# A change to a kernel

A Trainium2 kernel in Tile for eight cores. Each change is traced through the code before it is run; then its result is given, and at the end why.

## The inputs

From the reference program:

~~~python
kernel_name = 'mk_macaron_d1_jaxref_r4_291074'
~~~

The reference program's inputs, by name, type and shape, before any split over the cores:

~~~text
L0_attn_hidden_states: bfloat16 [2, 1024, 512]
L0_attn_W_in: bfloat16 [512, 4640]
L0_attn_b_in: bfloat16 [4640]
L0_attn_conv_w: bfloat16 [2560, 4]
L0_attn_conv_b: bfloat16 [2560]
L0_attn_A_log: bfloat16 [32]
L0_attn_D_param: bfloat16 [32]
L0_attn_dt_bias: bfloat16 [32]
L0_attn_norm_w: bfloat16 [2048]
L0_attn_W_out: bfloat16 [2048, 512]
L0_attn_b_out: bfloat16 [512]
L0_attn_mup_vector: bfloat16 [4640]
L0_ffn_gate_w: bfloat16 [8, 512]
L0_ffn_expert_w: bfloat16 [8, 512, 512]
L0_ffn_expert_b: bfloat16 [8, 512]
~~~

## The kernel

This version passes the check below.

~~~python
from concourse import bass, mybir
from concourse.libnrt import (
    PhysicalAddress,
    get_dma_mask_from_physical,
    logical_to_physical_core_id,
)
BF = mybir.dt.bfloat16
F32 = mybir.dt.float32
ACT = mybir.ActivationFunctionType
OP = mybir.AluOpType
EPS = 1e-5
E, D, H = 8, 512, 32
NZ, NX, NCH = 16, 20, 36
def input_shard_spec():
    return {"L0_attn_hidden_states": ("core_a", ("core_b", "hbm"), None)}
def _peer(arm, rank):
    logical = arm.logical - arm.logical % 8 + rank
    phys = logical_to_physical_core_id(logical, arm.node_id_4, trn_type="TRN2")
    return PhysicalAddress.from_phys(phys), get_dma_mask_from_physical(arm.pa.phys, phys)
def _mask_from(arm, rank):
    logical = arm.logical - arm.logical % 8 + rank
    phys = logical_to_physical_core_id(logical, arm.node_id_4, trn_type="TRN2")
    return get_dma_mask_from_physical(phys, arm.pa.phys)
def _bits(m):
    return bin(m).count("1")
def kernel(tc, ins, outs):
    with (
        tc.sbuf_pool(name="const", bufs=1) as cp,
        tc.sbuf_pool(name="big", bufs=1) as bp,
        tc.sbuf_pool(name="work", bufs=2) as wp,
        tc.psum_pool(name="ps", bufs=4) as pp,
    ):
        with tc.manual_schedule(engines={mybir.EngineType.PE}):
            _body(tc, ins, outs, cp, bp, wp, pp)
def _body(tc, ins, outs, cp, bp, wp, pp):
    nc = tc.nc
    out = outs[0]
    v, s, g, t = nc.vector, nc.scalar, nc.gpsimd, nc.tensor
    pid = nc.vector.partition_id()
    count = [0]
    def psum(shape, dt=F32, tag=None):
        if tag is None:
            tag = "my"[count[0] % 2]
            count[0] += 1
        return pp.tile(shape, dt, name="ps_" + tag, tag="ps_" + tag)
    q = nc.sync
    xin = cp.tile([128, 2, D], BF, name="xin")
    for c in range(2):
        q.dma_start(out=xin[:, c], in_=ins["L0_attn_hidden_states"][0, c * 128 : (c + 1) * 128])
    gw8 = cp.tile([8, D], BF, name="gw8")
    q.dma_start(out=gw8[:], in_=ins["L0_ffn_gate_w"][:, :])
    we = bp.tile([128, E, 4, D], BF, name="we")
    def load_expert(e):
        q.dma_start(out=we[:, e], in_=ins["L0_ffn_expert_w"][e].rearrange("(k p) o -> p k o", p=128))
    load_expert(0)
    load_expert(1)
    eb = cp.tile([8, D], BF, name="eb")
    q.dma_start(out=eb[:], in_=ins["L0_ffn_expert_b"][:, :])
    load_expert(2)
    load_expert(3)
    rows = cp.tile([128, 128], BF, name="rows")
    v.memset(rows[:], 0.0)
    ROW_B, ROW_M, ROW_CB, ROW_N = 0, 36, 72, 92
    q.dma_start(out=rows[0:36], in_=ins["L0_attn_b_in"][0:4608].rearrange("(r c) -> r c", c=128))
    q.dma_start(out=rows[36:72], in_=ins["L0_attn_mup_vector"][0:4608].rearrange("(r c) -> r c", c=128))
    q.dma_start(out=rows[72:92], in_=ins["L0_attn_conv_b"][:].rearrange("(r c) -> r c", c=128))
    q.dma_start(out=rows[92:108], in_=ins["L0_attn_norm_w"][:].rearrange("(r c) -> r c", c=128))
    cwr = cp.tile([NX, 128, 4], BF, name="cwr")
    q.dma_start(out=cwr[:], in_=ins["L0_attn_conv_w"][:, :].rearrange("(r c) k -> r c k", c=128))
    load_expert(4)
    load_expert(5)
    hb = cp.tile([128, 5, H], BF, name="hb")
    for i, src in enumerate(
        (
            ins["L0_attn_b_in"][4608:4640],
            ins["L0_attn_mup_vector"][4608:4640],
            ins["L0_attn_dt_bias"][:],
            ins["L0_attn_A_log"][:],
            ins["L0_attn_D_param"][:],
        )
    ):
        q.dma_start(out=hb[:, i], in_=src.partition_broadcast(128))
    load_expert(6)
    load_expert(7)
    w_in = ins["L0_attn_W_in"]
    wx = bp.tile([128, 4, 2592], BF, name="wx")
    for c0, c1 in ((2048, 2592), (0, 512), (512, 1024), (1024, 1536), (1536, 2048)):
        q.dma_start(out=wx[:, :, c0:c1], in_=w_in[:, 2048 + c0 : 2048 + c1].rearrange("(k p) c -> p k c", p=128))
    s.preload_act_table_set("natural_log_exp_and_others")
    gat = bp.tile([128, 7, 2, D], BF, name="gat")
    halo_in = cp.tile([3, D], BF, name="halo_in")
    st_in = bp.tile([128, 3, 512], BF, name="st_in")
    dec_in = cp.tile([128, 2, 8], F32, name="dec_in")
    ident = cp.tile([128, 128], BF, name="ident")
    g.memset(ident[:], 0.0)
    g.affine_select(ident[:], ident[:], [[-1, 128]], OP.not_equal, 1.0, base=0, channel_multiplier=1)
    onesb = cp.tile([128, 128], BF, name="onesb")
    g.memset(onesb[:], 1.0)
    epsc = cp.tile([128, 1], F32, name="epsc")
    g.memset(epsc[:], EPS)
    upper = cp.tile([128, 128], F32, name="upper")
    g.memset(upper[:], 1.0)
    g.affine_select(upper[:], upper[:], [[1, 128]], OP.is_ge, 0.0, base=0, channel_multiplier=-1)
    ones = cp.tile([128, 128], F32, name="ones")
    g.memset(ones[:], 1.0)
    causal = cp.tile([128, 128], BF, name="causal")
    g.memset(causal[:], 0.0)
    g.affine_select(causal[:], causal[:], [[1, 128]], OP.is_ge, -30000.0, base=0, channel_multiplier=-1)
    tri = cp.tile([128, 32], BF, name="tri")
    place = cp.tile([128, 224], BF, name="place")
    g.memset(place[:], 0.0)
    for i in range(4):
        P = slice(i * 32, i * 32 + 32)
        g.tensor_copy(tri[P], causal[P, P])
        g.tensor_copy(place[P, 96:128], ident[P, P])
    mean_w = cp.tile([128, 128], BF, name="mean_w")
    g.memset(mean_w[:], 1.0 / 256)
    sel = cp.tile([128, 128], BF, name="sel")
    g.memset(sel[:], 0.0)
    for i in range(4):
        g.memset(sel[i * 32 : i * 32 + 12, i * 32 : (i + 1) * 32], 1.0)
    flags = cp.tile([128, 8, 4], F32, name="flags")
    g.memset(flags[:], 0.0)
    fv = flags[:].rearrange("p (b k) d -> p b k d", b=2)
    g.memset(fv[:, :, 1:, 0], 1.0)
    for d in range(1, 4):
        g.memset(fv[:, :, : 4 - d, d], 1.0)
    lpre = bp.tile([128, 2, 8, 32], BF, name="lpre")
    rpre = bp.tile([128, 2, 8, 32], BF, name="rpre")
    g.memset(lpre[:], 1.0)
    g.memset(rpre[:], 1.0)
    g.memset(lpre[:, :, :, 27:32], 0.0)
    g.memset(rpre[:, :, :, 24:27], -30000.0)
    g.memset(rpre[:, :, :, 27:32], 0.0)
    for r in range(1, 4):
        for pre, sign in ((lpre, 1), (rpre, -1)):
            ap = pre[:].rearrange("p c g s -> p (c g) s")[:, :, 23 + r]
            g.affine_select(
                ap, ap, [[0, 16]], OP.is_ge, 0.0, base=-32 * r if sign > 0 else 32 * r - 1, channel_multiplier=sign
            )
    g.memset(gat[:], 0.0)
    cc_cm = tc.collective(
        replica_groups=[list(range(8))], shared_outs=[halo_in[:], st_in[:], gat[:], dec_in[:]], sems=7
    )
    cc = cc_cm.__enter__()
    idle = bp.tile([128, 512], BF, name="idle", tag="cfar")
    v.memset(idle[:], 0.0)
    pins = {"six": [], "silu": [], "late": []}
    stage = ["six"]
    def act6(*a, **k):
        i = s.activation(*a, **k)
        pins[stage[0]].append(i.ins)
        return i
    NOSYNC = mybir.DependencyInfo(mybir.DependencyClass.NoSync, mybir.DependencyReason.DATA)
    def table(name, earlier):
        load = s.preload_act_table_set(name)
        for i in earlier:
            tc.add_manual_dep(load.ins, i.name, NOSYNC, reason="table set")
        return load.ins
    def behind(load, ins_list):
        for i in ins_list:
            tc.add_manual_dep(i, load.name, NOSYNC, reason="table set")
    SYNC = mybir.DependencyInfo(mybir.DependencyClass.Sync, mybir.DependencyReason.DATA)
    normed, aggr, rstd, early, copied = [], [], [], [], []
    def layernorm(src, dst):
        with tc.high_priority():
            return _layernorm(src, dst)
    def centred(src, dst):
        with tc.high_priority():
            return _layernorm(src, dst, False)
    def _layernorm(src, dst, scaled=True):
        st = wp.tile([128, 6], F32, name="ln_st")
        i = v.bn_stats(st[:], src)
        if aggr:
            tc.add_manual_dep(i.ins, aggr[-1].ins.name, NOSYNC, reason="chunks in turn")
        mv = wp.tile([128, 2], F32, name="ln_mv")
        aggr.append(v.bn_aggr(mv[:], st[:]))
        if len(copied) == 1:
            tc.add_manual_dep(aggr[-1].ins, copied[0].ins.name, NOSYNC, reason="chunks in turn")
        if not scaled:
            aggr.append(v.tensor_scalar(dst, src, mv[:, 0:1], None, OP.subtract))
        ls = wp.tile([128, 1], F32, name="ln_ls")
        i = act6(ls[:], mv[:, 1:2], ACT.Ln, bias=epsc[:])
        for j in rstd[-1:] + (early if rstd else early[:1]):
            tc.add_manual_dep(i.ins, j.ins.name, NOSYNC, reason="chunks in turn")
        if rstd:
            early.clear()
        rs = wp.tile([128, 1], F32, name="ln_rs")
        rstd.append(act6(rs[:], ls[:], ACT.Exp, scale=-0.5))
        if scaled:
            normed.append(v.tensor_scalar(dst, src, mv[:, 0:1], rs[:], OP.subtract, OP.mult))
        return mv, rs
    def transpose4(dst, src, on_act=False):
        ps = psum([128, 4, 128], BF)
        for k in range(4):
            t.transpose(ps[:, k], src[:, k * 128 : (k + 1) * 128], ident[:])
        if on_act:
            early.append(act6(dst, ps[:], ACT.Copy))
        else:
            copied.append(v.tensor_copy(dst, ps[:]))
    def warm(n):
        for _ in range(n):
            ps = psum([128, 512])
            t.matmul(ps[:], idle[:, :128], idle[:], start=True, stop=True)
    class Moe:
        def __init__(self, c, src, first):
            self.c, self.src, self.first = c, src, first
            self.acc_in = src
            self.gx, self.gbc = gx[:, c], gbc[:, c]
            self.lt = None
        def raw(self):
            self.lt = wp.tile([128, 4, 128], BF, name="moe_lt", tag="bw")
            transpose4(self.lt[:], self.src, on_act=True)
        def inputs(self):
            xh = wp.tile([128, D], BF, name="moe_xh")
            self.mv, self.rs = centred(self.src, xh[:])
            self.hrs = wp.tile([128, 1], F32, name="moe_hrs")
            v.tensor_scalar(self.hrs[:], self.rs[:], 0.5, None, OP.mult)
            self.xh = xh
        def turn(self):
            self.xt = wp.tile([128, 4, 128], BF, name="moe_xt")
            with tc.high_priority():
                transpose4(self.xt[:], self.xh[:])
        def gates(self):
            with tc.high_priority():
                self._gates()
        def _gates(self):
            lt = self.lt or self.xt
            lg = psum([128, 8])
            for k in range(4):
                t.matmul(lg[:], lt[:, k], gwt[:, k], start=k == 0, stop=k == 3)
            if self.first:
                ls = wp.tile([128, 8], F32, name="moe_ls")
                nm = wp.tile([128, 1], F32, name="moe_nm")
                v.tensor_scalar(nm[:], self.mv[:, 0:1], -1.0, None, OP.mult)
                v.scalar_tensor_tensor(ls[:], sgw[:], nm[:], lg[:], OP.mult, OP.add)
            else:
                ls = lg
            top = wp.tile([128, 8], F32, name="moe_top")
            v.max(top[:], ls[:])
            neg = wp.tile([128, 1], F32, name="moe_neg")
            v.tensor_scalar(neg[:], top[:, 0:1], self.rs[:], -1.0, OP.mult, OP.mult)
            ex = wp.tile([128, 8], F32, name="moe_ex")
            act6(ex[:], ls[:], ACT.Exp, bias=neg[:], scale=self.rs[:])
            gt = wp.tile([128, 8], F32, name="moe_gt")
            sm = wp.tile([128, 1], F32, name="moe_sm")
            v.scalar_tensor_tensor(gt[:], ls[:], top[:, 1:2], ex[:], OP.is_ge, OP.mult, accum_out=sm[:])
            rc = wp.tile([128, 1], F32, name="moe_rc")
            v.reciprocal(rc[:], sm[:])
            self.gb = wp.tile([128, 2, 8], BF, name="moe_gb")
            v.tensor_scalar(self.gb[:, 1], gt[:], rc[:], self.hrs[:], OP.mult, OP.mult)
            self.last = v.tensor_scalar(self.gb[:, 0], gt[:], rc[:], 0.5, OP.mult, OP.mult)
            if self.first or self.c == 0:
                self.gt = wp.tile([128, 8], F32, name="moe_gf")
                v.tensor_scalar(self.gt[:], gt[:], rc[:], self.hrs[:], OP.mult, OP.mult)
        def rows(self):
            gp = psum([16, 128], BF)
            t.transpose(gp[:], self.gb[:].rearrange("p a e -> p (a e)"), ident[:])
            self.gtt = wp.tile([16, 128], BF, name="moe_gtt")
            act6(self.gtt[:], gp[:], ACT.Copy)
        def spread(self, es, pool=()):
            n = len(es)
            ps = psum([128, n, 128])
            for j, e in enumerate(es):
                t.matmul(ps[:, j], ident[:16, 8 + e : 9 + e].to_broadcast([16, 128]), self.gtt[:], start=True, stop=True)
            act6(self.gbc[:, es[0] : es[0] + n], ps[:], ACT.Copy)
            for e in es:
                (g if e in pool else v).tensor_tensor(
                    self.gx[:, e], self.xt[:], self.gbc[:, e].unsqueeze(1).to_broadcast([128, 4, 128]), OP.mult
                )
        def gated(self, es, cols=slice(0, D), dst=None, between=None):
            n = cols.stop - cols.start
            ps = psum([128, n])
            t.matmul(ps[:], self.gtt[:8], eb[:, cols], start=True, stop=False)
            for e in es:
                for k in range(4):
                    t.matmul(
                        ps[:], self.gx[:, e, k], we[:, e, k, cols], start=False, stop=e == es[-1] and k == 3,
                    )
                if between and e in between:
                    between[e]()
            v.tensor_tensor(xa[self.c][:, cols] if dst is None else dst, ps[:], self.acc_in[:, cols], OP.add)
        def expert(self, e, hold=False, mid=None):
            ps = psum([128, D])
            for k in range(4):
                t.matmul(ps[:], self.xt[:, k], we[:, e, k], start=k == 0, stop=k == 3)
                if mid and k == 1:
                    mid()
            def evacuate():
                self.evac = v.scalar_tensor_tensor(
                    xa[self.c][:], ps[:], self.gt[:, e : e + 1], self.acc_in, OP.mult, OP.add
                )
                self.acc_in = xa[self.c][:]
            if hold:
                return evacuate
            evacuate()
    xa = [bp.tile([128, D], F32, name="xa%d" % c) for c in range(2)]
    gx = bp.tile([128, 2, E, 4, 128], BF, name="gx", tag="ee")
    gbc = bp.tile([128, 2, E, 128], BF, name="gbc", tag="cdec")
    m1 = [Moe(c, xin[:, c], True) for c in range(2)]
    warm(4)
    gwt = cp.tile([128, 4, 8], BF, name="gwt")
    sgw = cp.tile([128, 8], F32, name="sgw")
    with tc.high_priority():
        m1[0].raw()
        m1[1].raw()
        ps = psum([128, 4, 8], BF)
        for k in range(4):
            t.transpose(ps[:, k], gw8[:, k * 128 : (k + 1) * 128], ident[:8, :8])
        early.append(act6(gwt[:], ps[:], ACT.Copy))
    m1[0].inputs()
    m1[0].turn()
    warm(1)
    with tc.high_priority():
        ps = psum([128, 8])
        for k in range(4):
            t.matmul(ps[:], onesb[:], gwt[:, k], start=k == 0, stop=k == 3)
        early.append(act6(sgw[:], ps[:], ACT.Copy))
    m1[0].gates()
    m1[1].inputs()
    m1[0].expert(0, mid=m1[1].turn)
    m1[1].gates()
    m1[1].expert(0)
    m1[0].expert(1)
    m1[1].expert(1)
    anchor = m1[1].evac.ins.name
    for m in m1:
        m.expert(2)
    m1[1].rows()
    m1[0].rows()
    m1[0].expert(3)
    m1[1].spread(range(4, 8))
    m1[1].expert(3)
    m1[0].spread(range(4, 8))
    def late(i):
        tc.add_manual_dep(i.ins, anchor, NOSYNC, reason="parameters wait")
    m1[1].gated(range(4, 8))
    ps = psum([128, 128], BF)
    t.transpose(ps[:], rows[:], ident[:])
    pv = cp.tile([128, 128], F32, name="pv")
    v.tensor_copy(pv[:], ps[:])
    cwk = cp.tile([NX, 4, 128], BF, name="cwk")
    late(v.tensor_copy(cwk[:], cwr[:].rearrange("r c k -> r k c")))
    ps = psum([128, 4, NX], BF)
    for k in range(4):
        t.transpose(ps[:, k], cwk[:, k], ident[:NX, :NX])
    cw = cp.tile([128, NX, 4], BF, name="cw")
    v.tensor_tensor(
        cw[:],
        ps[:].rearrange("p k r -> p r k"),
        pv[:, ROW_M + NZ : ROW_M + NCH].unsqueeze(2).to_broadcast([128, NX, 4]),
        OP.mult,
    )
    i64 = cp.tile([128, 64], BF, name="i64")
    late(v.tensor_tensor(i64[:], ident[:, 0:64], ident[:, 64:128], OP.add))
    dgb = bp.tile([128, 4, 4, 128], BF, name="dgb")
    for i in range(4):
        g.tensor_tensor(
            dgb[:, i],
            ident[:].unsqueeze(1).to_broadcast([128, 4, 128]),
            cw[:, 16 + i].unsqueeze(2).to_broadcast([128, 4, 128]),
            OP.mult,
        )
    dgx = bp.tile([128, 16, 4, 64], BF, name="dgx")
    for i in range(0, 16, 2):
        g.tensor_tensor(
            dgx[:, i : i + 2].rearrange("p a k c -> p (a k) c"),
            i64[:].unsqueeze(1).to_broadcast([128, 8, 64]),
            cw[:, i : i + 2].rearrange("p a k -> p (a k)").unsqueeze(2).to_broadcast([128, 8, 64]),
            OP.mult,
        )
    cws = cp.tile([128, NX], F32, name="cws")
    v.tensor_reduce(cws[:], cw[:], mybir.AxisListType.X, OP.add)
    cb = cp.tile([128, NX], F32, name="cb")
    v.tensor_tensor(cb[:], cws[:], pv[:, ROW_B + NZ : ROW_B + NCH], OP.mult)
    v.tensor_tensor(cb[:], cb[:], pv[:, ROW_CB : ROW_CB + NX], OP.add)
    cbx = cp.tile([128, 8, 2], F32, name="cbx")
    cbv = cb[:, 0:16].rearrange("p (a b) -> p a b", b=2)
    v.tensor_copy(cbx[0:64, :, 0], cbv[0:64, :, 0])
    v.tensor_copy(cbx[64:128, :, 0], cbv[0:64, :, 1])
    v.tensor_copy(cbx[0:64, :, 1], cbv[64:128, :, 1])
    v.tensor_copy(cbx[64:128, :, 1], cbv[64:128, :, 0])
    zb = cp.tile([128, NZ], F32, name="zb")
    v.tensor_tensor(zb[:], pv[:, ROW_B : ROW_B + NZ], pv[:, ROW_M : ROW_M + NZ], OP.mult)
    vf = cp.tile([128, 4], F32, name="vf")
    late(v.tensor_copy(vf[:], flags[:, bass.ds(pid, 1), :].rearrange("p a d -> p (a d)")))
    vs = vf[:, 1:4]
    vm1 = cp.tile([128, 1], F32, name="vm1")
    v.tensor_scalar(vm1[:], vf[:, 0:1], -1.0, None, OP.add)
    hb0 = cp.tile([128, NX], F32, name="hb0")
    v.tensor_scalar(hb0[:, 0:4], pv[:, ROW_B + NZ + 16 : ROW_B + NCH], vm1[:], None, OP.mult)
    v.tensor_scalar(hb0[:, 4:20], pv[:, ROW_B + NZ : ROW_B + NZ + 16], vm1[:], None, OP.mult)
    bsum = cp.tile([128, 4], F32, name="bsum")
    late(v.tensor_reduce(bsum[:], ident[:].rearrange("p (b q) -> p q b", q=4), mybir.AxisListType.X, OP.add))
    bhi = cp.tile([128, 1], F32, name="bhi")
    late(
        v.tensor_reduce(
            bhi[:], ident[:].rearrange("p (b s) -> p b s", s=32)[:, :, 24:32], mybir.AxisListType.XY, OP.add
        )
    )
    v.tensor_scalar(bsum[:], bsum[:], bhi[:], None, OP.max)
    bmask = bp.tile([128, 4, 128], BF, name="bmask", tag="stAb")
    late(v.tensor_copy(bmask[:], bsum[:].unsqueeze(2).to_broadcast([128, 4, 128])))
    dtb = cp.tile([128, H], F32, name="dtb")
    late(v.tensor_tensor(dtb[:], hb[:, 0], hb[:, 1], OP.mult))
    v.tensor_tensor(dtb[:], dtb[:], hb[:, 2], OP.add)
    nega = cp.tile([128, H], F32, name="nega")
    act6(nega[:], hb[:, 3], ACT.Exp)
    v.tensor_scalar(nega[:], nega[:], -1.0, None, OP.mult)
    xt = bp.tile([128, 4, 262], BF, name="xt")
    XS = (slice(0, 128), slice(131, 259))
    xhs = []
    def norm_chunk(c):
        xh = wp.tile([128, D], BF, name="m_xh", tag="moe_xh")
        layernorm(xa[c][:], xh[:])
        xhs.append(xh)
    def hsmall(name):
        return bp.tile([128, 2, H], F32, name=name)
    lw, dt, dA, lnd, wexp = map(hsmall, ("lw", "dt", "dA", "lnd", "wexp"))
    u, au, ew = map(hsmall, ("u", "au", "ew"))
    cv = bp.tile([128, 2, 2, H], F32, name="cv")
    rem = bp.tile([128, 2, 2, H], F32, name="rem")
    rowsT = bp.tile([128, 2, 2, 2, 128], BF, name="rowsT")
    lT = rowsT[:, :, 0]
    rT = bp.tile([128, 2, 2, 4, 128], BF, name="rT", tag="rT")
    cdec = bp.tile([128, 2, 2, 4, 128], BF, name="cdec", tag="cdec")
    dec = bp.tile([128, 2, 8], F32, name="dec")
    ee = bp.tile([128, 2, 2, 4, 4, 128], BF, name="ee", tag="ee")
    def dt_of(c):
        with tc.high_priority():
            _dt_of(c)
    def _dt_of(c):
        dtp = psum([128, H])
        for k in range(4):
            t.matmul(dtp[:], xt[:, k, XS[c]], wx[:, k, 2560:2592], start=k == 0, stop=k == 3)
        v.tensor_tensor(u[:, c], dtp[:], hb[:, 1], OP.mult)
        v.tensor_tensor(u[:, c], u[:, c], dtb[:], OP.add)
        v.scalar_tensor_tensor(au[:, c], u[:, c], -1.0, u[:, c], OP.mult, OP.max)
        act6(au[:, c], au[:, c], ACT.Exp, scale=-1.0)
        v.tensor_scalar(ew[:, c], au[:, c], 1.0, None, OP.add)
        act6(lw[:, c], ew[:, c], ACT.Ln)
        v.scalar_tensor_tensor(au[:, c], ew[:, c], -1.0, au[:, c], OP.add, OP.subtract)
        v.tensor_tensor(lw[:, c], lw[:, c], au[:, c], OP.subtract)
        v.scalar_tensor_tensor(dt[:, c], u[:, c], 0.0, lw[:, c], OP.max, OP.add)
        v.tensor_tensor(dA[:, c], dt[:, c], nega[:], OP.mult)
        v.tensor_scalar(dA[:, c], dA[:, c], -88.0, None, OP.max)
        v.tensor_scalar(lnd[:, c], dt[:, c], 6e-20, None, OP.max)
        act6(lnd[:, c], lnd[:, c], ACT.Ln)
    def gq(ap):
        return ap.rearrange("p (g q) -> p g q", q=4)
    def cumsum(c):
        with tc.high_priority():
            _cumsum(c)
    def _cumsum(c):
        csp = psum([128, 2, H], tag="m")
        t.matmul(csp[:, 0], upper[:], dA[:, c], start=True, stop=True)
        t.matmul(csp[:, 1], ones[:], dA[:, c], start=True, stop=True)
        v.tensor_copy(cv[:, c, 0], csp[:, 0])
        v.tensor_tensor(cv[:, c, 1], lnd[:, c], csp[:, 0], OP.subtract)
        for w in range(2):
            def part(i):
                tile = lpre if w else rpre
                return tile[:, c, :, w * 12 + i * 4 : w * 12 + i * 4 + 4]
            full, left = gq(cv[:, c, w]), gq(rem[:, c, w])
            v.tensor_copy(part(0), full)
            v.tensor_tensor(left, full, part(0), OP.subtract)
            v.tensor_copy(part(1), left)
            v.tensor_tensor(left, left, part(1), OP.subtract)
            v.tensor_copy(part(2), left)
        v.tensor_tensor(wexp[:, c], cv[:, c, 1], csp[:, 1], OP.add)
        act6(wexp[:, c], wexp[:, c], ACT.Exp)
    turned = {}
    def turn_rows(c):
        with tc.high_priority():
            _turn_rows(c)
    def _turn_rows(c):
        ps = psum([128, 2, 2, 128], BF, tag="m")
        for hf in range(2):
            t.transpose(ps[:, 0, hf], lpre[:, c, hf * 4 : hf * 4 + 4].rearrange("p a b -> p (a b)"), ident[:])
            t.transpose(ps[:, 1, hf], rpre[:, c, hf * 4 : hf * 4 + 4].rearrange("p a b -> p (a b)"), ident[:])
        v.tensor_copy(rowsT[:, c], ps[:])
        for hf in range(2):
            turned[c] = v.tensor_tensor(
                rT[:, c, hf],
                rowsT[:, c, 1, hf].unsqueeze(1).to_broadcast([128, 4, 128]),
                bmask[:],
                OP.mult,
            )
    def decays(c, tag="m"):
        for hf in range(2):
            cps = psum([128, 4, 128], tag=tag)
            t.matmul(cps[:], sel[:], rT[:, c, hf], start=True, stop=True)
            act6(cdec[:, c, hf], cps[:], ACT.Exp)
            act6(dec[:, c, hf * 4 : hf * 4 + 4], cps[:, :, 127], ACT.Exp)
    def scores(c, hf, tag="y"):
        dps = []
        for q4 in range(4):
            P = slice(q4 * 32, q4 * 32 + 32)
            dps.append(psum([128, 4, 128], tag=tag))
            t.matmul(dps[q4][:], lT[P, c, hf], rT[P, c, hf], start=True, stop=False, skip_group_check=True)
        for b in range(4):
            for q4 in range(4):
                P = slice(q4 * 32, q4 * 32 + 32)
                t.matmul(
                    dps[q4][:, :, b * 32 : b * 32 + 32], place[P, 96 - b * 32 : 224 - b * 32],
                    tri[P].unsqueeze(1).to_broadcast([32, 4, 32]),
                    start=False, stop=b == 3, skip_group_check=True,
                )
        for q4 in range(4):
            act6(ee[:, c, hf, q4], dps[q4][:], ACT.Exp)
    xb = bp.tile([128, NX, 259], BF, name="xb")
    order = [16, 17, 18, 19] + list(range(16))
    def wx_tile(i, k):
        return wx[:, k, order[i] * 128 : order[i] * 128 + 128]
    def proj_b(i):
        ps = psum([128, 4, 128], tag="m")
        for j in range(4):
            for k in range(4):
                t.matmul(ps[:, j], wx_tile(i + j, k), xt[:, k, XS[1]], start=k == 0, stop=k == 3)
        act6(xb[:, i : i + 4, 131:259], ps[:], ACT.Copy)
    def proj_a(i, tag="m"):
        n = min(3, NX - i)
        ps = psum([128, 3, 131], tag=tag)
        for j in range(n):
            for k in range(4):
                t.matmul(ps[:, j], wx_tile(i + j, k), xt[:, k, 0:131], start=k == 0, stop=k == 3)
        if i < 6:
            act6(xb[:, i : i + n, 3:131], ps[:, :n, 0:128], ACT.Copy)
        else:
            v.tensor_copy(xb[:, i : i + n, 3:131], ps[:, :n, 0:128])
        v.scalar_tensor_tensor(
            xb[:, i : i + n, 0:3], ps[:, :n, 128:131], vf[:, 0:1],
            hb0[:, i : i + n].unsqueeze(2).to_broadcast([128, n, 3]), OP.mult, OP.add,
        )
    norm_chunk(1)
    wz = bp.tile([128, 4, 2048], BF, name="wz")
    for c0 in range(0, 2048, 512):
        i = q.dma_start(out=wz[:, :, c0 : c0 + 512], in_=w_in[:, c0 : c0 + 512].rearrange("(k p) c -> p k c", p=128))
        tc.add_manual_dep(i.ins, normed[-1].ins.name, SYNC, reason="the halo leaves first")
    wo = bp.tile([128, 16, D], BF, name="wo")
    wo_src = ins["L0_attn_W_out"][:, :].rearrange("(t p) o -> p t o", p=128)
    for i in range(0, 16, 8):
        q.dma_start(out=wo[:, i : i + 8], in_=wo_src[:, i : i + 8])
    bo = cp.tile([128, D], BF, name="bo")
    q.dma_start(out=bo[:], in_=ins["L0_attn_b_out"][:].partition_broadcast(128))
    for arm in tc.SwitchCoreId([mybir.EngineType.Pool], n=128):
        me = arm.logical % 8
        pa, mask = _peer(arm, me // 4 * 4 + (me + 1) % 4)
        cc.remote_dma(
            halo_in[:], xhs[0][125:128], remote_sem=cc.sems[0], pid=pa.pnc, routing_id=pa.rid, dma_engine_mask=mask
        )
        cc.wait_inc(
            cc.sems[0], _bits(_mask_from(arm, me // 4 * 4 + (me + 3) % 4)), acquire=[halo_in[:]], expected_ns=2500
        )
    dd = bp.tile([128, 8, 4, 64], BF, name="dd")
    g.memset(dd[:], 0.0)
    for o, r in ((0, 0), (3, 0), (1, 1), (2, 1)):
        R = slice(r * 64, r * 64 + 64)
        g.tensor_tensor(
            dd[R, :, o],
            i64[R].unsqueeze(1).to_broadcast([64, 8, 64]),
            hb[R, 4].rearrange("p (a o) -> p a o", o=4)[:, :, o].unsqueeze(2).to_broadcast([64, 8, 64]),
            OP.mult,
        )
    m1[0].gated(range(4, 8), between={6: lambda: transpose4(xt[:, :, XS[1]], xhs[0][:])})
    norm_chunk(0)
    dt_of(1)
    proj_b(0)
    proj_b(4)
    proj_b(8)
    transpose4(xt[:, :, XS[0]], xhs[1][:])
    cumsum(1)
    proj_b(12)
    hp = psum([128, 4, 4], BF, tag="m")
    for k in range(4):
        t.transpose(hp[:, k, 0:3], halo_in[:, k * 128 : (k + 1) * 128], ident[:3, :3])
    with tc.high_priority():
        v.tensor_copy(xt[:, :, 128:131], hp[:, :, 0:3])
    dt_of(0)
    proj_b(16)
    turn_rows(1)
    proj_a(0)
    proj_a(3)
    scores(1, 0)
    cumsum(0)
    proj_a(6)
    decays(1)
    scores(1, 1)
    turn_rows(0)
    proj_a(9)
    decays(0)
    scores(0, 0)
    scores(0, 1, "m")
    proj_a(12, "y")
    proj_a(15, "y")
    proj_a(18, "y")
    dsend = bp.tile([128, 8], F32, name="dsend")
    v.tensor_tensor(dsend[:], dec[:, 0], dec[:, 1], OP.mult)
    for arm in tc.SwitchCoreId([mybir.EngineType.Pool], n=128):
        me = arm.logical % 8
        total = 0
        for d in range(1, 3):
            pa, mask = _peer(arm, me // 4 * 4 + (me + 4 - d) % 4)
            cc.remote_dma(
                dec_in[:, d - 1], dsend[:], remote_sem=cc.sems[5], pid=pa.pnc, routing_id=pa.rid, dma_engine_mask=mask
            )
            total += _bits(_mask_from(arm, me // 4 * 4 + (me + d) % 4))
        cc.wait_inc(cc.sems[5], total, acquire=[dec_in[:]], expected_ns=2500)
    wst = bp.tile([128, 3, 8], F32, name="wst")
    v.tensor_copy(wst[:, 0], vs[:, 0:1].to_broadcast([128, 8]))
    v.tensor_scalar(wst[:, 1], dec_in[:, 0], vs[:, 1:2], None, OP.mult)
    v.tensor_scalar(wst[:, 2], dec_in[:, 0], vs[:, 2:3], None, OP.mult)
    v.tensor_tensor(wst[:, 2], wst[:, 2], dec_in[:, 1], OP.mult)
    to_silu = table("silu_and_others", pins["six"])
    stage[0] = "silu"
    ssd = bp.tile([128, 4 * 2592], BF, name="ssd", tag="wx")
    xtok = ssd[:, 0:4096].rearrange("p (c n) -> p c n", c=2)
    zs = ssd[:, 4096:8192].rearrange("p (c t i) -> p c t i", c=2, t=NZ)
    btok = ssd[:, 8192:8704].rearrange("p (c n) -> p c n", c=2)
    xs = bp.tile([128, NX, 256], BF, name="xs")
    def conv_bc(i):
        ps = psum([128, 2, 256])
        for j in range(2):
            for k in range(4):
                t.matmul(ps[:, j], dgb[:, i + j, k], xb[:, i + j, k : k + 256], start=k == 0, stop=k == 3)
        for j in range(2):
            act6(xs[:, 16 + i + j], ps[:, j], ACT.Silu, bias=cb[:, 16 + i + j : 17 + i + j])
    lo, hi = slice(0, 64), slice(64, 128)
    def conv_pair(p):
        pa, pb = psum([128, 256], tag="m"), psum([128, 256], tag="y")
        for k in range(4):
            for rows_, tile, cols_, o in (
                (lo, 2 * p, lo, pa), (hi, 2 * p, hi, pb), (lo, 2 * p + 1, hi, pa), (hi, 2 * p + 1, lo, pb),
            ):
                t.matmul(
                    o[cols_], dgx[rows_, tile, k], xb[rows_, 4 + tile, k : k + 256],
                    start=k == 0, stop=k == 3, skip_group_check=True,
                )
        act6(xs[:, 2 * p], pa[:], ACT.Silu, bias=cbx[:, p, 0:1])
        act6(xs[:, 2 * p + 1], pb[:], ACT.Silu, bias=cbx[:, p, 1:2])
    def z_pair(i, tag=None):
        ps = psum([128, 2, 256], tag=tag)
        for j in range(2):
            for k in range(4):
                t.matmul(
                    ps[:, j].rearrange("p (c n) -> p c n", c=2), wz[:, k, (i + j) * 128 : (i + j + 1) * 128],
                    xt[:, k].rearrange("p (c n) -> p c n", c=2)[:, :, 0:128], start=k == 0, stop=k == 3,
                )
        for j in range(2):
            act6(
                zs[:, :, i + j], ps[:, j].rearrange("p (c n) -> p c n", c=2), ACT.Silu,
                scale=pv[:, ROW_M + i + j : ROW_M + i + j + 1], bias=zb[:, i + j : i + j + 1],
            )
    def tok_major(c, tiles, dst):
        ps = psum([128, len(tiles), 128], BF)
        for j, i in enumerate(tiles):
            t.transpose(ps[:, j], xs[:, i, c * 128 : c * 128 + 128], ident[:])
        v.tensor_copy(dst, ps[:].rearrange("p a b -> p (a b)"))
    gs = bp.tile([128, 4, 2, 2, 128], BF, name="gs", tag="dgb")
    def cross():
        gps = [psum([128, 2, 2, 128]) for _ in range(4)]
        for c in range(2):
            for hf in range(2):
                for q4 in range(4):
                    P = slice(q4 * 32, q4 * 32 + 32)
                    sl = slice(c * 128, c * 128 + 128)
                    t.matmul(gps[q4][:, c, hf], xs[P, 16 + hf, sl], xs[P, 18 + hf, sl], start=True, stop=True)
        for q4 in range(4):
            v.tensor_copy(gs[:, q4], gps[q4][:])
    def mix(c):
        return [
            v.tensor_tensor(
                ee[:, c, hf, q4], ee[:, c, hf, q4],
                gs[:, q4, c, hf].unsqueeze(1).to_broadcast([128, 4, 128]), OP.mult,
            )
            for hf in range(2)
            for q4 in range(4)
        ]
    def xtok_quad(p):
        for c in range(2):
            tok_major(c, range(4 * p, 4 * p + 4), xtok[:, c, 4 * p * 128 : (4 * p + 4) * 128])
    conv_bc(0)
    conv_bc(2)
    z_pair(0)
    conv_pair(0)
    conv_pair(1)
    conv_pair(2)
    for c in range(2):
        tok_major(c, (16, 17), btok[:, c])
    cross()
    conv_pair(3)
    xtok_quad(0)
    conv_pair(4)
    conv_pair(5)
    xtok_quad(1)
    conv_pair(6)
    conv_pair(7)
    xtok_quad(2)
    xtok_quad(3)
    z_pair(2)
    XO = {0: 0, 2: 64, 3: 128, 1: 192}
    def xh_tok(c, h):
        o = h // 4 * 256 + XO[h % 4]
        return xtok[:, c, o : o + 64]
    def xs_of(h):
        return h // 4 * 2 + (h % 4 in (1, 3))
    stA = bp.tile([128, 8, 64], F32, name="stA")
    stAb = bp.tile([128, 8, 64], BF, name="stAb", tag="stAb")
    stsend = bp.tile([128, 3, 512], BF, name="stsend")
    sacc = bp.tile([128, 8, 64], F32, name="sacc")
    def b64(ap):
        return ap.unsqueeze(2).to_broadcast([128, 8, 64])
    bws = []
    for c in range(2):
        bw = wp.tile([128, 8, 4, 32], BF, name="bw")
        g.tensor_tensor(
            bw[:],
            btok[:, c].rearrange("p (g s) -> p g s", s=32).unsqueeze(2).to_broadcast([128, 8, 4, 32]),
            gq(wexp[:, c]).unsqueeze(3).to_broadcast([128, 8, 4, 32]),
            OP.mult,
        )
        bws.append(bw)
    def state(c):
        ps = psum([128, 8, 64])
        for h in range(H):
            hf, q4, q_ = h // 16, h // 4 % 4, h % 4
            t.matmul(
                ps[q4 * 32 : q4 * 32 + 32, hf * 4 + q_], bws[c][:, h // 4, q_], xh_tok(c, h),
                start=h // 4 < 4 and q_ == 0, stop=True, skip_group_check=True,
            )
        return ps
    sp = [state(0), state(1)]
    with tc.high_priority():
        v.tensor_copy(stA[:], sp[0][:])
        v.tensor_tensor(sacc[:], stA[:], b64(dec[:, 1]), OP.mult)
        v.tensor_tensor(sacc[:], sacc[:], sp[1][:], OP.add)
        for d in range(3):
            sent = v.tensor_tensor(
                stsend[:, d].rearrange("p (a b) -> p a b", a=8), sacc[:], b64(wst[:, d]), OP.mult
            )
    g.tensor_copy(stAb[:], stA[:])
    for arm in tc.SwitchCoreId([mybir.EngineType.Pool], n=128):
        me = arm.logical % 8
        total = 0
        for d in range(1, 4):
            pa, mask = _peer(arm, me // 4 * 4 + (me + d) % 4)
            cc.remote_dma(
                st_in[:, d - 1], stsend[:, d - 1], remote_sem=cc.sems[1],
                pid=pa.pnc, routing_id=pa.rid, dma_engine_mask=mask,
            )
            total += _bits(_mask_from(arm, me // 4 * 4 + (me + 4 - d) % 4))
        cc.wait_inc(cc.sems[1], total, acquire=[st_in[:]], expected_ns=3500)
    mix(0)
    for c in range(2):
        for hf in range(2):
            v.tensor_tensor(
                cdec[:, c, hf],
                xs[:, 18 + hf, c * 128 : c * 128 + 128].unsqueeze(1).to_broadcast([128, 4, 128]),
                cdec[:, c, hf],
                OP.mult,
            )
    cfar = bp.tile([128, 2, 4, 128], BF, name="cfar", tag="cfar")
    g.tensor_tensor(
        cfar[:].rearrange("p f q i -> p (f q) i"), cdec[:, 1].rearrange("p f q i -> p (f q) i"),
        dec[:, 0].unsqueeze(2).to_broadcast([128, 8, 128]), OP.mult,
    )
    for i in range(4, NZ, 2):
        z_pair(i)
    def y_out(ys, h):
        hf, q4, q_ = h // 16, h // 4 % 4, h % 4
        return ys[q4][(q_ % 2) * 64 : (q_ % 2) * 64 + 64, hf * 2 + q_ // 2]
    def intra(c, ys, quads=range(4)):
        sl = slice(c * 128, (c + 1) * 128)
        for q4 in quads:
            for hf in range(2):
                for q_ in range(4):
                    h = hf * 16 + q4 * 4 + q_
                    t.matmul(
                        y_out(ys, h), dd[:, h // 4, q_], xs[:, xs_of(h), sl],
                        start=hf == 0 and q_ < 2, stop=False, skip_group_check=True,
                    )
                for q_ in range(4):
                    h = hf * 16 + q4 * 4 + q_
                    t.matmul(
                        y_out(ys, h), xh_tok(c, h), ee[:, c, hf, q4, q_], start=False, stop=False,
                        skip_group_check=True,
                    )
    hsum = bp.tile([128, 2, 512], BF, name="hsum", tag="rT")
    hin = hsum[:, 1].rearrange("p (h n) -> p h n", h=8)
    def inter(c, ys):
        terms = [(hin, cfar if c else cdec[:, 0])]
        if c:
            terms.insert(0, (stAb, cdec[:, 1]))
        for state_, dec_ in terms:
            for hf in range(2):
                for q_ in range(4):
                    for q4 in range(4):
                        P = slice(q4 * 32, q4 * 32 + 32)
                        t.matmul(
                            y_out(ys, hf * 16 + q4 * 4 + q_), state_[P, hf * 4 + q_], dec_[P, hf, q_],
                            start=False, stop=True, skip_group_check=True,
                        )
    yb = bp.tile([128, 2, NZ, 128], BF, name="yb", tag="xb")
    yn = bp.tile([128, 2, NZ, 128], BF, name="yn", tag="dgx")
    def pick(ap, q4):
        return ap.rearrange("p (f r) i -> p f r i", f=2)[:, :, q4 * 2 : q4 * 2 + 2]
    def gate(c, ys, q4):
        v.tensor_tensor(
            pick(yb[:, c], q4), ys[q4][:].rearrange("p (f r) i -> p f r i", f=2), pick(zs[:, c], q4), OP.mult
        )
    def rms(c, q4):
        sq = wp.tile([128, 2, 2, 128], BF, name="sq", tag="moe_xt")
        if q4 == 3 or (c and q4 == 1):
            (g if c else v).tensor_tensor(sq[:], pick(yb[:, c], q4), pick(yb[:, c], q4), OP.mult)
        else:
            act6(sq[:], pick(yb[:, c], q4), ACT.Square)
        ps = psum([128, 2, 128], tag="y")
        for r in range(2):
            t.matmul(ps[:], mean_w[:], sq[:, :, r], start=r == 0, stop=r == 1)
        act6(ps[:], ps[:], ACT.Ln, bias=epsc[:])
        rb = wp.tile([128, 2, 128], BF, name="rms_r", tag="moe_xh")
        act6(rb[:], ps[:], ACT.Exp, scale=-0.5)
        v.tensor_tensor(
            pick(yn[:, c], q4), pick(yb[:, c], q4), rb[:].unsqueeze(2).to_broadcast([128, 2, 2, 128]), OP.mult
        )
    def out_proj(c, ps, q4):
        for i in (q4 * 2, q4 * 2 + 1, 8 + q4 * 2, 9 + q4 * 2):
            t.matmul(ps[:], yn[:, c, i], wo[:, i], start=i == 0, stop=i == 15)
        if q4 == 3:
            v.tensor_tensor(xa[c][:], ps[:], xa[c][:], OP.add)
    to_exp = table("natural_log_exp_and_others", pins["silu"])
    stage[0] = "late"
    for c in range(2):
        g.tensor_tensor(xa[c][:], xa[c][:], bo[:], OP.add)
    ysA = [psum([128, 4, 128], tag="y") for _ in range(4)]
    intra(0, ysA)
    with tc.high_priority():
        v.tensor_tensor(hsum[:, 0], st_in[:, 0], st_in[:, 1], OP.add)
        v.tensor_tensor(hsum[:, 1], hsum[:, 0], st_in[:, 2], OP.add)
    for i in mix(1):
        tc.add_manual_dep(i.ins, sent.ins.name, NOSYNC, reason="the states leave first")
    for i in range(16):
        if i < 10:
            x = v.tensor_scalar(wo[:, i], wo[:, i], pv[:, ROW_N + i : ROW_N + i + 1], None, OP.mult)
            tc.add_manual_dep(x.ins, turned[0].ins.name, NOSYNC, reason="the decays first")
        else:
            g.tensor_scalar(wo[:, i], wo[:, i], pv[:, ROW_N + i : ROW_N + i + 1], None, OP.mult)
    ysB = [psum([128, 4, 128], tag="m") for _ in range(4)]
    inter(0, ysA)
    with tc.high_priority():
        for q4 in range(4):
            gate(0, ysA, q4)
    intra(1, ysB, (0, 1, 2))
    rms(0, 0)
    intra(1, ysB, (3,))
    rms(0, 1)
    inter(1, ysB)
    po = [psum([128, D], tag="y"), None]
    rms(0, 2)
    rms(0, 3)
    for q4 in range(4):
        gate(1, ysB, q4)
    out_proj(0, po[0], 0)
    out_proj(0, po[0], 1)
    rms(1, 0)
    out_proj(0, po[0], 2)
    rms(1, 1)
    out_proj(0, po[0], 3)
    rms(1, 2)
    po[1] = psum([128, D], tag="m")
    out_proj(1, po[1], 0)
    rms(1, 3)
    out_proj(1, po[1], 1)
    gx = bp.tile([128, 2, E, 4, 128], BF, name="gx2", tag="ee")
    gbc = bp.tile([128, 2, E, 128], BF, name="gbc2", tag="cdec")
    m2 = [Moe(c, xa[c][:], False) for c in range(2)]
    m2[0].inputs()
    out_proj(1, po[1], 2)
    m2[0].turn()
    out_proj(1, po[1], 3)
    m2[0].gates()
    m2[1].inputs()
    for e in range(2):
        m2[0].expert(e)
    held = [m2[0].expert(2, True)]
    m2[1].turn()
    m2[0].rows()
    held.append(m2[0].expert(3, True))
    m2[1].gates()
    with tc.high_priority():
        m2[0].spread(range(5, 8), pool=(6, 7))
    held.append(m2[0].expert(4, True))
    for evacuate in held:
        evacuate()
        tc.add_manual_dep(m2[0].evac.ins, m2[1].last.ins.name, NOSYNC, reason="gates first")
    ob = bp.tile([128, 2, D], BF, name="ob", tag="xt")
    of = out[:, :, :].rearrange("b s d -> (b s) d").rearrange("(r c p) d -> p r c d", c=2, p=128)
    def gather(c, cols, sem):
        for arm in tc.SwitchCoreId([mybir.EngineType.Pool], n=128):
            me = arm.logical % 8
            if me:
                pa, mask = _peer(arm, 0)
                cc.remote_dma(
                    gat[:, me - 1, c, cols], ob[:, c, cols], remote_sem=sem,
                    pid=pa.pnc, routing_id=pa.rid, dma_engine_mask=mask,
                )
            else:
                cc.wait_inc(
                    sem, sum(_bits(_mask_from(arm, r)) for r in range(1, 8)), acquire=[gat[:, :, c, cols]],
                    expected_ns=2500,
                )
    def store(c, cols):
        nc.sync.dma_start(out=of[:, 0, c, cols], in_=ob[:, c, cols])
        nc.sync.dma_start(out=of[:, 1:8, c, cols], in_=gat[:, :, c, cols])
    m2[0].gated(
        range(5, 8), dst=ob[:, 0],
        between={5: m2[1].rows, 6: lambda: m2[1].spread(range(4)), 7: lambda: m2[1].spread(range(4, 8))},
    )
    gather(0, slice(0, D), cc.sems[2])
    store(0, slice(0, D))
    for sem, cols, ready in (
        (3, slice(0, 256), slice(0, 256)), (4, slice(256, 384), None), (6, slice(384, 512), slice(256, 512)),
    ):
        m2[1].gated(range(8), cols, ob[:, 1, cols])
        gather(1, cols, cc.sems[sem])
        if ready:
            store(1, ready)
    behind(to_silu, pins["silu"])
    behind(to_exp, pins["late"])
    cc_cm.__exit__(None, None, None)
~~~

## The check

Each version is built for the chip and then run in the instruction-level simulator with its race detector on. The run must end, and the outputs must be finite and agree with the reference within bounds. A version can fail by a data race, a semaphore race, a deadlock, NaN or inf, wrong values, a read of memory that it has not written, or a refusal by the build. The simulator fills memory that was never written with NaN and refuses most reads of bytes that still belong to an earlier tile. Tile gives a tile its slot at its first write; tiles of one tag take their slots in the order in which the code first writes them, while other ready work may be reordered; a deadlock over slots is found when the kernel is built. The race detector takes semaphore waits and drains, with what follows from them, as order. Queue order serves between TensorE's matmuls and transposes, except in the row-tile case below; on another engine it does not order a compute instruction's write after an earlier compute instruction's read, whatever the distance. It also counts as data races, when nothing orders them, two engines on one PSUM bank and 32-partition quadrant, reads included; two matmuls from different row tiles of one tiling mode into one bank and quadrant; and two Pool instructions in which different Q7 cores both read or both write the same 16 partitions, the cores being counted from each operand's start partition. A wait on an engine's compute instruction covers its earlier compute instructions. Most reads of SBUF or PSUM bytes last written under another tensor's name are refused, padding included.

## Change 1, to the kernel above

~~~diff
--- before.py
+++ after.py
@@ -569,8 +569,8 @@
     proj_b(4)
     proj_b(8)
     transpose4(xt[:, :, XS[0]], xhs[1][:])
+    proj_b(12)
     cumsum(1)
-    proj_b(12)
     hp = psum([128, 4, 4], BF, tag="m")
     for k in range(4):
         t.transpose(hp[:, k, 0:3], halo_in[:, k * 128 : (k + 1) * 128], ident[:3, :3])
@@ -588,10 +588,10 @@
     scores(1, 1)
     turn_rows(0)
     proj_a(9)
+    proj_a(12)
     decays(0)
     scores(0, 0)
     scores(0, 1, "m")
-    proj_a(12, "y")
     proj_a(15, "y")
     proj_a(18, "y")
     dsend = bp.tile([128, 8], F32, name="dsend")
@@ -769,16 +769,24 @@
     def y_out(ys, h):
         hf, q4, q_ = h // 16, h // 4 % 4, h % 4
         return ys[q4][(q_ % 2) * 64 : (q_ % 2) * 64 + 64, hf * 2 + q_ // 2]
-    def intra(c, ys, quads=range(4)):
+    def intra(c, ys, pair):
         sl = slice(c * 128, (c + 1) * 128)
-        for q4 in quads:
+        def direct(q4, qs, first):
             for hf in range(2):
-                for q_ in range(4):
+                for q_ in qs:
+                    yield q4, hf, q_, first and hf == 0
+        for turn_ in range(2):
+            stay, cross_ = (pair[turn_], pair[1 - turn_])
+            for a, b in zip(direct(stay, (0, 1), turn_ == 0), direct(cross_, (2, 3), turn_ == 0)):
+                for q4, hf, q_, first in (a, b):
                     h = hf * 16 + q4 * 4 + q_
+                    R = lo if q_ in (0, 3) else hi
                     t.matmul(
-                        y_out(ys, h), dd[:, h // 4, q_], xs[:, xs_of(h), sl],
-                        start=hf == 0 and q_ < 2, stop=False, skip_group_check=True,
+                        y_out(ys, h), dd[R, h // 4, q_], xs[R, xs_of(h), sl],
+                        start=first, stop=False, skip_group_check=True,
                     )
+            q4 = pair[turn_]
+            for hf in range(2):
                 for q_ in range(4):
                     h = hf * 16 + q4 * 4 + q_
                     t.matmul(
@@ -833,7 +841,8 @@
     for c in range(2):
         g.tensor_tensor(xa[c][:], xa[c][:], bo[:], OP.add)
     ysA = [psum([128, 4, 128], tag="y") for _ in range(4)]
-    intra(0, ysA)
+    intra(0, ysA, (0, 1))
+    intra(0, ysA, (2, 3))
     with tc.high_priority():
         v.tensor_tensor(hsum[:, 0], st_in[:, 0], st_in[:, 1], OP.add)
         v.tensor_tensor(hsum[:, 1], hsum[:, 0], st_in[:, 2], OP.add)
@@ -850,9 +859,9 @@
     with tc.high_priority():
         for q4 in range(4):
             gate(0, ysA, q4)
-    intra(1, ysB, (0, 1, 2))
+    intra(1, ysB, (0, 1))
+    intra(1, ysB, (2, 3))
     rms(0, 0)
-    intra(1, ysB, (3,))
     rms(0, 1)
     inter(1, ysB)
     po = [psum([128, D], tag="y"), None]
~~~

### Trace

1. Hunks in order.
- Hunk 1: `proj_b(12)` moves ahead of `cumsum(1)`. Touches tag `ps_m` order only.
- Hunk 2: `proj_a(12, "y")` becomes `proj_a(12)`, tag `m`, ahead of `decays(0)`. Touches `ps_m`, `ps_y`, `xb[:, 12:15]`.
- Hunk 3: `intra` takes `pair`. The direct term uses 64 rows `R` of `dd` and `xs`, and is interleaved over two banks with a new `start` rule.
- Hunk 4: `ysA` is filled by pairs (0,1), then (2,3).
- Hunk 5: `ysB` is filled by the same pairs, all before `rms(0, 0)`.

2. Hunk 1. Does `cumsum(1)` feed `proj_b(12)` or the reverse? `proj_b(12)` reads `wx` and `xt[:, k, XS[1]]`, written by the transpose inside `m1[0].gated`. `cumsum(1)` reads `dA` and `lnd` of chunk 1, set by `dt_of(1)`. Neither needs the other. Both take tag `m` explicitly, so `count` does not move. Each m tile is released by ACT or DVE readers whose inputs come from earlier PE work. Closed.

3. Hunk 2. The m tiles are now: decays(1) two, turn_rows(0) one, proj_a(9), proj_a(12), decays(0) two, scores(0,1) four. With `bufs=4`, proj_a(12) waits for the first decays(1) tile, read by two `act6` calls. Those need only `sel` times `rT[:, 1]`, which is earlier. The first decays(0) tile waits for the second of decays(1), and its second for turn_rows(0). The y tiles become scores(1,0), scores(1,1), scores(0,0), four each, then proj_a(15) and proj_a(18). Those last two wait for scores(0,0), read by Exp on ACT. No wait points forward on PE. `i=12` still takes the `v.tensor_copy` arm, and `n = min(3, 8)` is 3. Explicit tags leave the parity of later `psum` calls alone. Closed.

4. Hunk 3, operand rows. Does `R` hold the right head? The writer of `dd` is `((0, 0), (3, 0), (1, 1), (2, 1))`: o=0 and 3 sit on rows 0–63, o=1 and 2 on 64–127. The code has `R = lo if q_ in (0, 3) else hi`, the same. For `xs`, `conv_pair` puts rows lo of tile 2p in `pa[lo]` (head 0), rows lo of 2p+1 in `pa[hi]` (head 2), rows hi of 2p in `pb[hi]` (head 1), rows hi of 2p+1 in `pb[lo]` (head 3). So `xs[2p]` has q0 low and q2 high; `xs[2p+1]` has q3 low and q1 high. `xs_of` gives 2p for q0 and q2, 2p+1 for q1 and q3. The dropped rows of `dd` are the zeros of its memset, so the sum is unchanged. Both operands start at the same partition, 0 or 64, and the output starts at 0 or 64: a legal 64×64 tile position by the Trainium skill's TensorE page.

5. Generators by hand for `pair=(0,1)`. Turn 0 has stay=0, cross=1. Trips: (0,hf0,q0),(1,hf0,q2); (0,hf0,q1),(1,hf0,q3); then the same with hf1. Each generator yields four, so `zip` drops none. Turn 1 has stay=1, cross=0 and fills q0,q1 of bank 1 and q2,q3 of bank 0. Over both turns every bank gets all eight direct products once and all eight `ee` products once, the latter under `q4 = pair[turn_]`. `pair=(2,3)` is alike.

6. Accumulation bits. Can a `start` wipe a live sum? `first and hf == 0` with `turn_ == 0` gives, in bank 0, start for q0 (partitions 0–63, column block 0) and q1 (64–127, block 0). In bank 1 it gives start for q2 and q3, block 1. Each is the first matmul in its bank and quadrants. The Trainium skill's PSUM page says `first_mm` clears the whole 2 KiB bank on the written quadrants, and a flagless matmul overwrites clear bits. Block index `hf * 2 + q_ // 2` separates hf and q_//2. In bank 0 the `ee` product for q2 lands in block 1 before its direct product: bits clear, so it overwrites, and turn 1's direct product adds. In bank 1, q0 of turn 1 overwrites block 0, and `ee` then adds. Addition order is free. Closed.

7. Row tiles. Do two 64-row tiles hit one bank and quadrant? Turn 0: bank 0 gets row tile 0 into quadrants 0–1 (q0) and row tile 64 into 2–3 (q1). Bank 1 gets row tile 64 into 0–1 (q2) and row tile 0 into 2–3 (q3). Within a turn each bank and quadrant sees one row tile. Across turns it changes: bank 1 quadrants 0–1 go from row tile 64 (q2) to row tile 0 (q0). Between them stand the eight `ee` matmuls of pair[0], K=128 with columns both low and high. A 128-row matmul occupies both row tiles, so it is not another row tile of the 64-row mode. It stands behind the row-64 write, and the row-0 write stands behind it in the same rows. The TensorE page says matmuls start and end in program order. Bank 0, q0 then q2, passes through the same eight. This closes if the detector follows queue order through a full-row matmul; that is the remaining exposure.

8. Neighbours. After the pairs, `inter` uses 32-row tiles, one `P` per bank `ys[q4]`: another tiling mode, preceded by full-row `ee` matmuls of the last pair. One row tile per bank remains. Closed.

9. Hunks 4 and 5, slots. First writes of `ysA` are 0, 1, 2, 3, the creation order, since `a` precedes `b`. `ysB` likewise. `ysB` fills all four m slots; earlier m tiles are read by ACT or DVE with no need of later PE. `rms(0, 0)` takes a y slot, freed by `gate(0, ysA, q4)`, which needs `inter(0, ysA)`, issued earlier.

10. Does moving quad 3 before `rms(0, 0)` close a loop? `intra(1)` needs `mix(1)` on DVE, pinned only after `sent`, and `xs` and `xtok`, all complete from earlier PE. `mix(1)` needs nothing from rms. `rms(0, 0)` only fires later; its readers do not hold an m slot. No cycle.

11. Forecast. Rows, heads, start flags and slots all close. The riskiest access is the change of row tile in one bank between turns, covered by the K=128 `ee` block inside `for hf in range(2)` after the zip. The version is expected to pass.

Verdict before the run: it passes the check (chance of passing: 77 in 100).

### Result

The version failed with a data race.

~~~text
concourse.bass_interp.WorkerRaceCondition: Worker process crashed during simulation: 1 (exit code 1), 2 (exit code 1), 3 (exit code 1), 4 (exit code 1), 5 (exit code 1), 6 (exit code 1), 7 (exit code 1), 8 (exit code 1)
Worker 1 raised bass_rust.PsumBankConflict: PSUM bank conflict (core 0): PE WRITE(ps_y_2613) and the earlier PE WRITE(ps_y_2613) both use PSUM bank 5, partitions 0-31, and nothing orders them: the earlier instruction is PE instruction #1444 and engine PE is only synchronized with PE instructions through #1352. PSUM collision: two Tensor Engine matmuls from different row tiles (stationary operands at SBUF partitions 64 and 0, tiling mode 64x64) write the same PSUM bank quadrant (partitions 0-63 and 0-63) without ordering. The PE array runs different row tiles of one tiling mode concurrently; on [cut]
Prior Instruction I-2621 :  PE Matmult out=[dt.float32@ps_y_2613_set+384:[[512, 64], [1, 128]]] in=[dt.bfloat16@xs_1646_set+330240:[[5120, 64], [1, 128]], dt.bfloat16@dd_794_set+132480:[[2048, 64], [1, 64]]] start_tensor_calc=False stop_tensor_calc=False tile_size=(64, 64) tile_position=(64, 0) ldweights=False  layer=timed_kernel
Current Instruction I-2632 :  PE Matmult out=[dt.float32@ps_y_2613_set:[[512, 64], [1, 128]]] in=[dt.bfloat16@xs_1646_set+512:[[5120, 64], [1, 128]], dt.bfloat16@dd_794_set+256:[[2048, 64], [1, 64]]] start_tensor_calc=False stop_tensor_calc=False tile_size=(64, 64) tile_position=(0, 0) ldweights=False  layer=timed_kernel
Prior Instruction Traceback:
File "kernel.py", line 34, in kernel
_body(tc, ins, outs, cp, bp, wp, pp)
File "kernel.py", line 844, in _body
intra(0, ysA, (0, 1))
File "kernel.py", line 784, in intra
t.matmul(
~~~

## Trying a fix

The message reports two PE writes to `ps_y_2613`, bank 5, partitions 0-31. The prior one, I-2621, starts at +384, row tile 64: block 3, so hf 1, `q_` 2, in turn 0. The current one, I-2632, starts at +0, row tile 0: hf 0, `q_` 0, turn 1. Both belong to `ys[1]`. After I-2621 come two direct products and eight `ee` products, hence the distance of 11. Those `ee` products write only `ys[0]`, and K=128 queue order does not bridge the row tiles; step 7 relied on it. The line `R = lo if q_ in (0, 3) else hi` set this off. Each bank quadrant must see one 64-row tile, in `ys[0]` and both other pairs too. Full rows in turn 1 supply that and keep turn 0's concurrent narrow products.

~~~diff
--- before.py
+++ after.py
@@ -781,5 +781,5 @@
                 for q4, hf, q_, first in (a, b):
                     h = hf * 16 + q4 * 4 + q_
-                    R = lo if q_ in (0, 3) else hi
+                    R = slice(0, 128) if turn_ else lo if q_ in (0, 3) else hi
                     t.matmul(
                         y_out(ys, h), dd[R, h // 4, q_], xs[R, xs_of(h), sl],
~~~

Each bank now gets 64-row products only in turn 0, one row tile per quadrant; later direct products use K=128. The detector had already passed row-64 writes followed by K=128 `ee` writes in `ys[0]`, so this change of mode should pass. The added `dd` rows are zero, and starts and slots do not change. `inter` stays in its 32-row mode. The remaining risk is a fault in the reordered `ysB` or y slots that the early stop hid. Chance of passing: 84 in 100.

The patched version passed the check.

The pass confirms the cause: with full rows in turn 1, no bank quadrant sees two row tiles of the 64-row mode, and no wait is added. It gives up half of the narrow direct products, those of turn 1. A completion wait would also serve, so "must see one 64-row tile" is too strong. "both other pairs" is three: `intra` is called four times. The slot hunks were not tested alone, nor the patched version on a chip.

## Why change 1 failed

The rule comes from the check text: queue order between TensorE instructions does not serve across row tiles. Two such writes in one bank and quadrant, from different row tiles of one tiling mode, need a wait or a drain between them.

The kernel before the change used all 128 rows of `dd` and `xs` in the direct term, so that term had no row tiles to set against each other.

The Trainium skill's PSUM page gives two writes from different row tiles of one mode into one bank and quadrant as a measured collision. What the full-row matmuls in between do for this pair on a chip was not run.

The trace in hindsight. Step 7 found the right place, bank 1 quadrants 0-1 going from row tile 64 to row tile 0, and then closed it with "A 128-row matmul occupies both row tiles". It assumed that queue order through a full-row matmul counts as order. The check says that queue order serves "except in the row-tile case below". The step leaned on the TensorE page's program-order statement and did not weigh the PSUM page's warning that software must synchronise row tiles.

The same exposure holds for bank 0 (q0 then q2), for quadrants 2-3 and for the other calls of `intra`; full rows in turn 1 remove it in all of them. Step 8 held: the patched version ran `inter` in its 32-row mode with no wait added before it, and passed. The last step, naming this access riskiest, should have made it the finding. Steps 4 to 6 on rows, heads and start flags stand against the code.

To carry over. When a matmul is narrowed to fewer rows, list the row tile of every write to each bank and quadrant. Where two of one tiling mode differ, require a wait or a drain between them, give them one row tile or different banks, or keep one of them at full rows, since full-row matmuls in between gave no order here.
